# A change to a kernel

A Trainium2 kernel in raw Bass. Each change is traced through the code before it is run; then its result is given, and at the end why.

## The inputs

From the reference program:

~~~python
kernel_name = 'mk_flamingo_gated_d4_seqx_r4_5fc337'
~~~

The reference program's inputs, by name, type and shape:

~~~text
x: float32 [4, 512, 512]
ctx_512: float32 [4, 512, 128]
g_xattn: float32 [4]
g_ffn: float32 [4]
L0_xattn_W_k: float32 [128, 128]
L0_xattn_b_k: float32 [128]
L0_xattn_ln_gamma: float32 [512]
L0_xattn_ln_beta: float32 [512]
L0_ffn_W_syn: float32 [2048, 512]
L0_ffn_b_syn: float32 [2048]
L0_ffn_W_out: float32 [512, 2048]
L0_ffn_b_out: float32 [512]
L0_ffn_gamma: float32 [512]
L0_ffn_beta: float32 [512]
L1_xattn_Wq: float32 [128, 128]
L1_xattn_Wk: float32 [128, 128]
L1_xattn_gamma_raw: float32 []
L1_ffn_weight: float32 [512, 512]
L1_ffn_scale_weight: float32 [512]
L1_ffn_bias: float32 [512]
L2_xattn_Wq: float32 [2048, 512]
L2_xattn_w_kc_q: float32 [16, 128, 384]
L2_xattn_w_kc_kv: float32 [16, 128, 128]
L2_xattn_W_qr: float32 [16, 384, 64]
L2_xattn_W_kr: float32 [16, 128, 64]
L2_xattn_Wo: float32 [512, 2048]
L2_ffn_select_weight: float32 [8, 512, 8]
L2_ffn_select_mean_diff: float32 [8, 512]
L2_ffn_imp_center: float32 [8]
L2_ffn_imp_slope: float32 [8]
L2_ffn_lora_update: float32 [8, 512, 8]
L2_ffn_lora_degen: float32 [8, 512, 8]
L2_ffn_bias_w: float32 [8, 512]
L2_ffn_debias_w: float32 [8, 512]
L3_xattn_Wq: float32 [512, 512]
L3_xattn_Wkv_expand: float32 [1024, 128]
L3_xattn_Wout: float32 [512, 512]
L3_ffn_gate_w: float32 [2, 512]
L3_ffn_w_gate: float32 [2, 2048, 512]
L3_ffn_w_up: float32 [2, 2048, 512]
L3_ffn_w_down: float32 [2, 512, 2048]
~~~

## The kernel

This version passes the check below. Parts that the changes do not touch are left out, as marked.

~~~python
import math
from contextlib import ExitStack
import numpy as np
import concourse.bass as bass
from concourse import mybir
F32 = mybir.dt.float32
F32R = mybir.dt.float32r
ALU = mybir.AluOpType
ACT = mybir.ActivationFunctionType
AX = mybir.AxisListType
P = 128
B, S, D, DC = 4, 512, 512, 128
TILES = B * S // P
TB = S // P
C = D // P
HID = 2048
HC = HID // P
A_WORDS = 3 * B * S + 3 * DC + 1 + 11 * S + 16
BANK = 512
LN_EPS = 1e-5
class InOrder:
    def __init__(self, eng, sem):
        self.eng, self.sem, self.base, self.n = eng, sem, 0, 0
    def __call__(self, instruction):
        self.n += 1
        instruction.then_inc(self.sem, 1)
        self.eng.wait_ge(self.sem, self.base + self.n)
    def later(self, instruction):
        self.n += 1
        instruction.then_inc(self.sem, 1)
    def enter(self, i, per):
        outer = (self.base, self.n)
        self.base, self.n = self.base + self.n + i * per, 0
        return outer
    def leave(self, outer, turns, per):
        assert self.n == per, f"{self.sem}: {self.n} steps a turn, not {per}"
        self.base, self.n = outer[0], outer[1] + turns * per
def program(nc, inp, out, stages=8):
    ctx = ExitStack()
    with ctx:
        sems = {}
        def sem(name):
            if name not in sems:
                sems[name] = ctx.enter_context(nc.semaphore(name))
            return sems[name]
        def sb(name, shape, dt=F32, where=ctx):
            return where.enter_context(nc.sbuf_tensor(name, shape, dt))
        ps = ctx.enter_context(nc.psum_tensor("ps", [P, 8, BANK], F32))
        X = sb("X", [P, TILES, D])
        tg = sb("tg", [P, 8])
        ident = sb("ident", [P, P])
        ones = sb("ones", [P, P])
        minus_half = sb("minus_half", [P, TB])
        xn = sb("xn", [P, TB, D])
        xT_hi = sb("xT_hi", [P, C, S], F32R)
        xT_lo = sb("xT_lo", [P, C, S], F32R)
        ln_stats = sb("ln_stats", [P, TB, 6])
        ln_mv = sb("ln_mv", [P, TB, 2])
        ln_var = sb("ln_var", [P, TB])
        ln_rstd = sb("ln_rstd", [P, TB])
        abs_sums = sb("abs_sums", [P, 2 * B])
        def mm3(pe, o, l_hi, l_lo, r_hi, r_lo, start, stop):
            pe.matmul(o, l_hi, r_hi, start=start, stop=False)
            pe.matmul(o, l_hi, r_lo, start=False, stop=False)
            return pe.matmul(o, l_lo, r_hi, start=False, stop=stop)
        def plain(eng):
            eng.sem_inc(sem("plain"), 1)
        def end_stage(eng, n):
            eng.drain().then_inc(sem("stage_done"), 1)
            eng.wait_ge(sem("stage_done"), 4 * (n + 1))
        def ln_turn(s, i):
            return B * "abcdefgh".index(s) + i
        def norm_vector(dve, k, s, i, X=X):
            for j in range(TB):
                k(dve.bn_stats(ln_stats[:, j, :], X[:, i * TB + j, :]))
            for j in range(TB):
                plain(dve)
                k(dve.bn_aggr(ln_mv[:, j, :], ln_stats[:, j, :]))
            dve.tensor_scalar(ln_var[:, :], ln_mv[:, :, 1], LN_EPS, None, ALU.add).then_inc(sem("ln_var"), 1)
            dve.wait_ge(sem("ln_rstd"), ln_turn(s, i) + 1)
            for j in range(TB):
                dve.tensor_scalar(xn[:, j, :], X[:, i * TB + j, :], ln_mv[:, j, 0:1], ln_rstd[:, j:j + 1],
                                  ALU.subtract, ALU.mult).then_inc(sem("ln_xn"), 1)
            dve.wait_ge(sem("ln_xn"), TB * (ln_turn(s, i) + 1))
            for j in range(TB):
                dve.wait_ge(sem("ln_xT_hi"), TB * ln_turn(s, i) + j + 1)
                q = slice(j * P, (j + 1) * P)
                dve.tensor_tensor(xT_lo[:, :, q], ps[:, j % 2, :].rearrange("p (c t) -> p c t", c=C),
                                  xT_hi[:, :, q].bitcast(F32), ALU.subtract).then_inc(sem("ln_xT"), 1)
            dve.wait_ge(sem("ln_xT"), TB * (ln_turn(s, i) + 1))
        def norm_pool(pool, s, i):
            pool.wait_ge(sem("ln_var"), ln_turn(s, i) + 1)
            pool.tensor_tensor(ln_rstd[:, :], ln_var[:, :], minus_half[:, :], ALU.pow).then_inc(sem("ln_rstd"), 1)
        def norm_tensor(pe, s, i):
            for j in range(TB):
                pe.wait_ge(sem("ln_xn"), TB * ln_turn(s, i) + j + 1)
                if j >= 2:
                    pe.wait_ge(sem("ln_xT"), TB * ln_turn(s, i) + j - 1)
                for c in range(C):
                    t = pe.transpose(ps[:, j % 2, c * P:(c + 1) * P], xn[:, j, c * P:(c + 1) * P], ident[:, :])
                t.then_inc(sem("ln_xT_ps"), 1)
            pe.wait_ge(sem("ln_xT"), TB * (ln_turn(s, i) + 1))
        def norm_scalar(act, s, i):
            for j in range(TB):
                act.wait_ge(sem("ln_xT_ps"), TB * ln_turn(s, i) + j + 1)
                act.activation(xT_hi[:, :, j * P:(j + 1) * P], ps[:, j % 2, :].rearrange("p (c t) -> p c t", c=C),
                               ACT.Copy).then_inc(sem("ln_xT_hi"), 1)
        def search_turn(s, i):
            return (B * "bc".index(s) + i) * (ROUNDS + 1)
        def search_round(s, i):
            return (B * "bc".index(s) + i) * ROUNDS
        def search_vector(dve, k, i, data, junk, low, step, other, cand, cnt, take, kth):
            mine, theirs = slice(0, 2), slice(2, 4)
            for v in (low, step, cand):
                k.later(dve.tensor_scalar(v[:, theirs], v[:, theirs], -1.0, None, ALU.mult))
            dve.wait_ge(k.sem, k.base + k.n)
            dve.sem_inc(sem("search_set"), 1)
            plain(dve)
            with dve.Fori(0, ROUNDS // 2) as r:
                outer = k.enter(r, 2 * SEARCH_STEPS)
                for now, then in ((step, other), (other, step)):
                    k.later(dve.tensor_scalar(then[:, mine], now[:, mine], 0.5, None, ALU.mult))
                    for j in (0, 1):
                        k(dve.tensor_scalar(junk, data[:, j, :], cand[:, j:j + 1], 0.0, ALU.is_ge, ALU.add, accum_out=cnt[:, j:j + 1]))
                    k(dve.scalar_tensor_tensor(take[:, mine], cnt[:, mine], float(kth), now[:, mine], ALU.is_ge, ALU.mult))
                    k(dve.tensor_tensor(low[:, mine], low[:, mine], take[:, mine], ALU.add))
                    k(dve.tensor_tensor(cand[:, mine], low[:, mine], then[:, mine], ALU.add))
                k.leave(outer, ROUNDS // 2, 2 * SEARCH_STEPS)
        def search_vector_end(dve, k, s, i, low):
            dve.wait_ge(sem("search_try"), search_turn(s, i + 1))
            k(dve.tensor_scalar(low[:, 2:4], low[:, 2:4], -1.0, None, ALU.mult))
        def search_pool(pool, k, s, i, low, step, cand, cnt, take, kth, n):
            theirs = slice(2, 4)
# ... lines 134 to 136 left out
            with pool.Fori(0, ROUNDS) as r:
# ... lines 138 to 140 left out
                plain(pool)
                k(pool.tensor_scalar(take, cnt, float(2 * kth - n), None, ALU.is_ge))
                k(pool.tensor_tensor(take, take, step, ALU.mult))
                k.later(pool.tensor_tensor(low, low, take, ALU.add))
                k(pool.tensor_scalar(step, step, 0.5, None, ALU.mult))
                pool.tensor_tensor(cand, low, step, ALU.add).then_inc(sem("search_try"), 1)
                k.leave(outer, ROUNDS, 4)
        def search_scalar(act, s, i, data, junk, cand, cnt):
            with act.Fori(0, ROUNDS) as r:
                act.wait_ge(sem("search_try"), search_turn(s, i) + r + 1)
                t = search_round(s, i) + r
                for j in (2, 3):
                    act.activation(junk, data[:, j, :], ACT.Sign, bias=cand[:, j:j + 1], accum_out=cnt[:, j:j + 1])\
                        .then_inc(sem("search_count"), 1)
                    act.wait_ge(sem("search_count"), 2 * t + j - 1)
        stack = {}
        def mem(stage):
            stack[stage] = ExitStack()
            return lambda name, shape, dt=F32: sb(name, shape, dt, stack[stage])
        m = mem("A")
        a_ctxT = m("a_ctxT", [P, B * S])
# ... lines 162 to 172 left out
        a_st = m("a_st", [P, 16])
        m("a_pad", [P, C * HID + 2 * HID - A_WORDS])
        b_raw_syn, b_raw_out = m("b_raw_syn", [P, C * HID]), m("b_raw_out", [P, C * HID])
        stack["A"].close()
        m = mem("B")
        b_tsyn = m("b_tsyn", [P, C, HID], F32R)
        b_junk = m("b_junk", [P, 2, HID], mybir.dt.bfloat16)
        b_bsyn = m("b_bsyn", [P, HID])
        b_tout = m("b_tout", [P, HC, D], F32R)
        b_z = m("b_z", [P, TB, HID])
        b_y = m("b_y", [P, D])
        b_hT_hi, b_hT_lo = m("b_hT_hi", [P, HC, P], F32R), m("b_hT_lo", [P, HC, P], F32R)
        b_rows = m("b_rows", [P, 3, D])
        b_st = m("b_st", [P, 16])
        b_tk = m("b_tk", [P, 8, TB])
        stack["B"].close()
        b_weights = [w[:, :, :].rearrange("p a n -> p (a n)") for w in (b_tsyn, b_tout)]
        b_raw = [w[:, :] for w in (b_raw_syn, b_raw_out)]
        b_hT = [(b_hT_hi, b_hT_lo), tuple(w[:, :, :].rearrange("p c (a t) -> p (c a) t", t=P) for w in (xT_hi, xT_lo))]
        b_tmp = b_junk[:, :, :].rearrange("p a n -> p (a n)")
# ... lines 193 to 229 left out
        e_qkw_kept = nc.dram_tensor("e_qkw_kept", (E_HEADS // 2, P, 2, E_QKW), F32, kind="Internal").ap()
        e_g_kept = nc.dram_tensor("e_g_kept", (E_HEADS // 2, P, 2, 2 * D), F32, kind="Internal").ap()
# ... lines 232 to 279 left out
        def _(sp):
# ... lines 281 to 291 left out
            if stages > 1:
                for dst, src in zip(b_raw, (inp["wsynT"], inp["woutT"])):
                    sp.dma_start(dst, src).then_inc(sem("b_in"), 16)
            if stages > 1:
                sp.wait_ge(sem("stage_done"), 4)
# ... lines 297 to 338 left out
            if stages > 6:
# ... lines 340 to 344 left out
                with sp.Fori(0, B) as i:
                    sp.wait_ge(sem("g_ctx_used"), i + 1)
                    sp.dma_start(g_ctxT[:, :], inp["ctxT"][:, bass.ts(i, S)]).then_inc(sem("g_ctx_in"), 16)
            if stages > 7:
                sp.wait_ge(sem("stage_done"), 28)
# ... lines 350 to 362 left out
        def _(pool):
            k = InOrder(pool, sem("pool_steps"))
            k(pool.memset(ident[:, :], 0.0))
            k(pool.memset(ones[:, :], 1.0))
            k(pool.memset(minus_half[:, :], -0.5))
            pool.affine_select(out=ident[:, :], in_=ident[:, :], compare_op=ALU.not_equal, fill=1.0, base=0,
# ... lines 369 to 375 left out
            if stages > 1:
                with pool.Fori(0, B) as i:
                    o = k.enter(i, 4 * ROUNDS)
                    norm_pool(pool, "b", i)
                    search_pool(pool, k, "b", i, *(b_tk[:, r, :] for r in (0, 1, 3, 4, 5)), SYN_K, HID)
                    k.leave(o, B, 4 * ROUNDS)
                    for j in range(TB):
                        pool.wait_ge(sem("b_y_var"), i * TB + j + 1)
                        pool.tensor_tensor(b_st[:, 8:9], b_st[:, 7:8], minus_half[:, 0:1], ALU.pow).then_inc(sem("b_y_rstd"), 1)
                end_stage(pool, 1)
            for n, name in enumerate("cdefgh", 2):
# ... lines 387 to 459 left out
                def e_qk_scalar(turn, d):
                    u = d % 2
                    for w in range(2):
                        act.wait_ge(sem("qk_ps"), QK_AHEAD + turn * E_BODY + d * 2 + w + 1)
                        act.activation(e_qk_hi[:, u, w, :], ps[:, 2 + w, :], ACT.Copy).then_inc(sem("qk_hi"), 1)
                def e_exp_scalar(h, a, t):
                    act.wait_ge(sem("score_max"), h * TB + t + 1)
                    act.activation(e_p[:, a, t, :], ps[:, t % 2, :], ACT.Exp, bias=e_st[:, a, t:t + 1],
                                   accum_out=e_st[:, a, 4 + t:5 + t]).then_inc(sem("exp"), 1)
                def e_head_scalar(turn, hh, tail=False):
                    h = turn * E_BODY + hh
                    for what, t in E_STEPS:
                        if what == "scores" and not (tail and hh == E_BODY - 1):
                            e_exp_scalar(h + 1, (hh + 1) % 2, t)
                        if what == "turned":
                            act.wait_ge(sem("pT_ps"), h * TB + t + 1)
                            act.activation(e_pT_hi[:, t, :], ps[:, 2 + t % 2, :], ACT.Copy).then_inc(sem("pT_hi"), 1)
                    if hh % 2 == 0 and not (tail and hh == E_BODY - 2):
                        e_qk_scalar(turn, hh // 2 + 1)
                    act.wait_ge(sem("head_ps"), h + 1)
                    act.activation(e_cT_hi[:, hh % 2, :], ps[:, 1, :], ACT.Copy).then_inc(sem("head_hi"), 1)
# ... lines 481 to 534 left out
                def g_qk_scalar(n, g):
                    act.wait_ge(sem("scores_ps"), TB * (G_HEADS_BEFORE + n * 4))
                    act.activation(g_qk_hi[:, 0, :], g_qT[:, g, :], ACT.Copy).then_inc(sem("qk_hi"), 1)
                    act.activation(g_qk_hi[:, 1, :], g_kT[:, g, :], ACT.Copy).then_inc(sem("qk_hi"), 1)
                def g_v_scalar(n):
                    act.wait_ge(sem("g_v_ps"), n + 1)
                    act.activation(g_v_hi[:, :, :], ps[:, 6, :].rearrange("p (t d) -> p t d", t=TB), ACT.Copy).then_inc(sem("g_v_hi"), 1)
                def g_exp_scalar(h, hh):
                    for t in range(TB):
                        act.wait_ge(sem("score_max"), h * TB + t + 1)
                        act.activation(g_p[:, t, 0:(t + 1) * P], ps[:, t, 0:(t + 1) * P], ACT.Exp, bias=g_st[:, hh % 2, t:t + 1],
                                       accum_out=g_st[:, hh % 2, 4 + t:5 + t]).then_inc(sem("exp"), 1)
# ... lines 547 to 581 left out
                def h_gu_scalar(m_, u):
                    n = 2 * m_ + u
                    act.wait_ge(sem(f"h_gu_in{u}"), 16 * (m_ + 1))
                    act.wait_ge(sem("h_gu_ps"), n + 1)
                    act.activation(h_w_hi[:, u, 0:2 * D], h_w[:, u, 0:2 * D], ACT.Copy).then_inc(sem("h_gu_hi"), 1)
                def h_d_scalar(m_, u):
                    n = 2 * m_ + u
                    act.wait_ge(sem(f"h_d_in{u}"), 16 * (m_ + 1))
                    act.wait_ge(sem("h_down"), n + 1)
                    act.activation(h_w_hi[:, u, 2 * D:], h_w[:, u, 2 * D:], ACT.Copy).then_inc(sem("h_d_hi"), 1)
                def h_hidden_scalar(n, u):
                    act.wait_ge(sem("h_gu_ps"), n + 3)
                    act.activation(h_sg[:, u, :], ps[:, u, :], ACT.Silu).then_inc(sem("h_sg"), 1)
                    act.wait_ge(sem("h_h"), n + 3)
                    act.activation(h_h_hi[:, u, :], h_h[:, u, :], ACT.Copy).then_inc(sem("h_h_hi"), 1)
                with act.Fori(0, B) as i:
                    h_gu_scalar(i * HC, 0)
                    h_gu_scalar(i * HC, 1)
                    h_d_scalar(i * HC, 0)
                    norm_scalar(act, "h", i)
                    act.wait_ge(sem("h_logit"), i + 1)
                    act.activation(h_l[:, 2, :, :], h_l[:, 1, :, :], ACT.Exp).then_inc(sem("h_le"), 1)
                    with act.Fori(0, HC - 1) as f:
                        m_ = i * HC + f
                        h_hidden_scalar(2 * m_, 0)
                        h_gu_scalar(m_ + 1, 0)
                        h_d_scalar(m_, 1)
                        h_hidden_scalar(2 * m_ + 1, 1)
                        h_gu_scalar(m_ + 1, 1)
                        h_d_scalar(m_ + 1, 0)
                    last = (i + 1) * HC - 1
                    h_hidden_scalar(2 * last, 0)
                    h_d_scalar(last, 1)
                    h_hidden_scalar(2 * last + 1, 1)
                end_stage(act, 7)
        @block.vector
        def _(dve):
            k = InOrder(dve, sem("dve_steps"))
            dve.wait_ge(sem("x_in"), 48)
            dve.wait_ge(sem("consts"), 1)
            dve.wait_ge(sem("tg"), 1)
            dve.wait_ge(sem("weights_hi"), HI_BEFORE["a"] + 2)
            k(dve.tensor_tensor(a_ctx_lo[:, :], a_ctxT[:, :], a_ctx_hi[:, :].bitcast(F32), ALU.subtract))
            dve.tensor_tensor(a_wk_lo[:, :], a_wk[:, :], a_wk_hi[:, :].bitcast(F32), ALU.subtract).then_inc(sem("weights"), 1)
            dve.wait_ge(sem("weights"), READY["a"])
            with dve.Fori(0, B) as i:
                per = 2 * TB + TB * 9
                o = k.enter(i, per)
                norm_vector(dve, k, "a", i)
                dve.wait_ge(sem("a_kvT_hi"), i + 1)
                dve.tensor_tensor(a_kvT_lo[:, :], a_kvT[:, :], a_kvT_hi[:, :].bitcast(F32), ALU.subtract).then_inc(sem("a_kvT"), 1)
                dve.wait_ge(sem("a_kv_hi"), i + 1)
                dve.tensor_tensor(a_kv_lo[:, :, :], ps[:, 3, :].rearrange("p (t d) -> p t d", t=TB),
                                  a_kv_hi[:, :, :].bitcast(F32), ALU.subtract).then_inc(sem("a_kv"), 1)
                dve.wait_ge(sem("a_oT_hi"), i + 1)
                dve.tensor_tensor(a_oT_lo[:, :], ps[:, 4, :], a_oT_hi[:, :].bitcast(F32), ALU.subtract).then_inc(sem("a_oT"), 1)
                for j in range(TB):
                    n = i * TB + j
                    sim = ps[:, 5 + j % 2, :]
                    dve.wait_ge(sem("a_sim_ps"), n + 1)
                    k(dve.bn_stats(a_st[:, 0:6], sim))
                    plain(dve)
                    k(dve.bn_aggr(a_st[:, 11:13], a_st[:, 0:6]))
                    dve.tensor_scalar(a_st[:, 7:8], a_st[:, 12:13], float(D) ** -1, 1e-6, ALU.mult, ALU.add).then_inc(sem("a_sim_var"), 1)
                    dve.wait_ge(sem("a_sim_rstd"), n + 1)
                    k(dve.tensor_scalar(a_st[:, 13:14], a_st[:, 8:9], float(D) ** -0.5, None, ALU.mult))
                    dve.tensor_scalar(a_sim[:, :], sim, a_st[:, 11:12], a_st[:, 13:14], ALU.subtract, ALU.mult)\
                        .then_inc(sem("a_sim_used"), 1)
                    dve.wait_ge(sem("a_sim_used"), n + 1)
                    k(dve.tensor_tensor(a_sim[:, :], a_sim[:, :], a_gamma[:, :], ALU.mult))
                    k(dve.tensor_tensor(a_sim[:, :], a_sim[:, :], a_beta[:, :], ALU.add))
                    k(dve.tensor_reduce(a_st[:, 6:7], a_sim[:, :], AX.X, ALU.max))
                    dve.tensor_scalar(a_st[:, 9:10], a_st[:, 6:7], -1.0, None, ALU.mult).then_inc(sem("a_max"), 1)
                    dve.wait_ge(sem("a_exp"), n + 1)
                    k(dve.reciprocal(a_st[:, 14:15], a_st[:, 10:11]))
                    k(dve.tensor_tensor(a_st[:, 15:16], a_st[:, 14:15], tg[:, 0:1], ALU.mult))
                    k(dve.scalar_tensor_tensor(X[:, n, :], a_exp[:, :], a_st[:, 15:16], X[:, n, :], ALU.mult, ALU.add))
                if stages > 1:
                    dve.wait_ge(sem("b_in"), 32)
                    for w in range(2):
                        dve.tensor_reduce(abs_sums[:, bass.ds(i + w * B, 1)], b_raw[w][:, bass.ts(i, HID)], AX.X, ALU.add,
                                           apply_absolute_value=True).then_inc(sem("b_abs"), 1)
                k.leave(o, B, per)
            end_stage(dve, 0)
            if stages > 1:
                dve.wait_ge(sem("b_abs"), 2 * B)
                for w in range(2):
                    dve.tensor_reduce(b_st[:, w:w + 1], abs_sums[:, w * B:(w + 1) * B], AX.X, ALU.add).then_inc(sem("b_abs"), 1)
                dve.wait_ge(sem("b_abs_ps"), 1)
                for w, (dst, raw) in enumerate(zip(b_weights, b_raw)):
                    k(dve.tensor_scalar(b_st[:, 2 + w:3 + w], ps[:, 2, w:w + 1], 1.0 / (HID * D), None, ALU.mult))
                    k(dve.tensor_scalar(b_st[:, 4:5], b_st[:, 2 + w:3 + w], 1e-8, 0.5, ALU.add, ALU.mult))
                    k(dve.tensor_scalar(b_st[:, 5:6], b_st[:, 4:5], -1.0, None, ALU.mult))
                    for h in range(2):
                        half = slice(h * 2 * HID, (h + 1) * 2 * HID)
                        k(dve.tensor_scalar(b_tmp, raw[:, half], b_st[:, 5:6], None, ALU.is_lt))
                        k(dve.scalar_tensor_tensor(dst[:, half], raw[:, half], b_st[:, 4:5], b_tmp, ALU.is_gt, ALU.subtract))
                dve.wait_ge(sem("b_rows_in"), 64)
                k(dve.tensor_scalar(b_rows[:, 1:3, :], b_rows[:, 1:3, :], tg[:, 4:5], None, ALU.mult))
                dve.sem_inc(sem("weights"), 1)
                with dve.Fori(0, B) as i:
                    per = 2 * TB + TB + 3 + 3 + ROUNDS * SEARCH_STEPS + 1 + TB + TB * 7
                    o = k.enter(i, per)
                    norm_vector(dve, k, "b", i)
                    for j in range(TB):
                        for q in range(4):
                            n = (i * TB + j) * 4 + q
                            dve.wait_ge(sem("b_z_ps"), n + 1)
                            dve.scalar_tensor_tensor(b_z[:, j, q * BANK:(q + 1) * BANK], ps[:, 4 + q, :], b_st[:, 2:3],
                                                     b_bsyn[:, q * BANK:(q + 1) * BANK], ALU.mult, ALU.add).then_inc(sem("b_z_used"), 1)
                    low, step, other, cand, cnt, take = (b_tk[:, r, :] for r in range(6))
                    dve.wait_ge(sem("b_z_used"), 16 * (i + 1))
                    for j in range(TB):
                        k(dve.tensor_reduce(step[:, j:j + 1], b_z[:, j, :], AX.X, ALU.max))
                    k(dve.tensor_scalar(step, step, 0.0, 0.5, ALU.max, ALU.mult))
                    k(dve.memset(low, 0.0))
                    k(dve.tensor_copy(cand, step))
                    search_vector(dve, k, i, b_z, b_junk[:, 0, :], low, step, other, cand, cnt, take, SYN_K)
                    search_vector_end(dve, k, "b", i, low)
                    for j in range(TB):
                        k(dve.scalar_tensor_tensor(b_z[:, j, :], b_z[:, j, :], low[:, j:j + 1], b_z[:, j, :], ALU.is_ge, ALU.mult))
                        dve.sem_inc(sem("b_h"), 1)
                    def b_hT_vector(j):
                        n = i * TB + j
                        for q in range(4):
                            hi, lo = (w[:, 4 * q:4 * q + 4, :] for w in b_hT[j % 2])
                            dve.wait_ge(sem("b_hT_hi"), n * 4 + q + 1)
                            dve.tensor_tensor(lo, ps[:, q, :].rearrange("p (c t) -> p c t", c=4), hi.bitcast(F32), ALU.subtract)\
                                .then_inc(sem("b_hT"), 1)
                    b_hT_vector(0)
                    for j in range(TB):
                        n = i * TB + j
                        if j + 1 < TB:
                            b_hT_vector(j + 1)
                        dve.wait_ge(sem("b_y_ps"), n + 1)
                        dve.scalar_tensor_tensor(b_y[:, :], ps[:, 4 + j % 2, :], b_st[:, 3:4], xn[:, j, :], ALU.mult, ALU.add)\
                            .then_inc(sem("b_y_used"), 1)
                        dve.wait_ge(sem("b_y_used"), n + 1)
                        k(dve.tensor_tensor(b_y[:, :], b_y[:, :], b_rows[:, 0, :], ALU.add))
                        k(dve.bn_stats(b_st[:, 9:15], b_y[:, :]))
                        plain(dve)
                        k(dve.bn_aggr(b_st[:, 4:6], b_st[:, 9:15]))
                        dve.tensor_scalar(b_st[:, 7:8], b_st[:, 5:6], LN_EPS, None, ALU.add).then_inc(sem("b_y_var"), 1)
                        dve.wait_ge(sem("b_y_rstd"), n + 1)
                        k(dve.tensor_scalar(b_y[:, :], b_y[:, :], b_st[:, 4:5], b_st[:, 8:9], ALU.subtract, ALU.mult))
                        k(dve.tensor_tensor(b_y[:, :], b_y[:, :], b_rows[:, 1, :], ALU.mult))
                        k(dve.tensor_tensor(b_y[:, :], b_y[:, :], b_rows[:, 2, :], ALU.add))
                        k(dve.tensor_tensor(X[:, n, :], X[:, n, :], b_y[:, :], ALU.add))
                    k.leave(o, B, per)
                end_stage(dve, 1)
            if stages > 2:
                dve.wait_ge(sem("c_in"), 48)
                dve.wait_ge(sem("weights_hi"), HI_BEFORE["c"] + 2)
                k(dve.tensor_tensor(c_ctx_lo[:, :], c_ctxT[:, :], c_ctx_hi[:, :].bitcast(F32), ALU.subtract))
                dve.tensor_tensor(c_w_lo[:, :, :], c_w[:, :, :], c_w_hi[:, :, :].bitcast(F32), ALU.subtract).then_inc(sem("weights"), 1)
                dve.wait_ge(sem("c_g"), 1)
                k(dve.tensor_scalar(c_g[:, 1:2], c_g[:, 1:2], 1.0, None, ALU.add))
                k(dve.reciprocal(c_g[:, 1:2], c_g[:, 1:2]))
                k(dve.tensor_scalar(c_g[:, 2:3], c_g[:, 1:2], -1.0, 1.0, ALU.mult, ALU.add))
                k(dve.tensor_tensor(c_g[:, 2:3], c_g[:, 2:3], tg[:, 1:2], ALU.mult))
                k(dve.tensor_scalar(c_g[:, 3:4], c_g[:, 1:2], 0.5, None, ALU.mult))
                k(dve.tensor_tensor(c_g[:, 3:4], c_g[:, 3:4], tg[:, 1:2], ALU.mult))
                with dve.Fori(0, B) as i:
# ... lines 745 to 753 left out
                    for j in range(TB):
                        k(dve.tensor_reduce(step[:, j:j + 1], c_sim[:, j, :], AX.X, ALU.max))
                        k(dve.tensor_reduce(low[:, j:j + 1], c_sim[:, j, :], AX.X, ALU.min))
                    k(dve.tensor_tensor(step, step, low, ALU.subtract))
                    k(dve.tensor_scalar(step, step, 0.5, None, ALU.mult))
                    k(dve.tensor_tensor(cand, low, step, ALU.add))
                    search_vector(dve, k, i, c_sim, c_junk[:, 0, :], low, step, other, cand, cnt, take, SIM_K)
                    search_vector_end(dve, k, "c", i, low)
                    dve.wait_ge(sem("c_e"), TB * (i + 1))
                    for j in range(TB):
                        k(dve.tensor_scalar(c_a[:, j, :], c_a[:, j, :], 1.0, None, ALU.add))
                        k(dve.reciprocal(c_a[:, j, :], c_a[:, j, :]))
                        k(dve.scalar_tensor_tensor(c_a[:, j, :], c_sim[:, j, :], low[:, j:j + 1], c_a[:, j, :], ALU.is_ge, ALU.mult))
# ... lines 767 to 776 left out
            if stages > 3:
                dve.wait_ge(sem("d_in"), 48)
                for c in range(C):
                    dve.tensor_tensor(d_w[:, c, :], d_w[:, c, :], d_rows[:, 0, :], ALU.mult).then_inc(sem("d_ws"), 1)
                k(dve.tensor_scalar(d_rows[:, 1, :], d_rows[:, 1, :], tg[:, 5:6], None, ALU.mult))
                dve.wait_ge(sem("weights_hi"), HI_BEFORE["d"] + 1)
                dve.tensor_tensor(d_w_lo[:, :, :], d_w[:, :, :], d_w_hi[:, :, :].bitcast(F32), ALU.subtract).then_inc(sem("weights"), 1)
# ... lines 784 to 796 left out
            if stages > 4:
                dve.wait_ge(sem("e_tables"), 32)
                dve.memset(e_zero[:, :].bitcast(F32), 0.0).then_inc(sem("e_zero"), 1)
                def e_qk_vector(turn, d):
                    u = d % 2
                    for w in range(2):
                        dve.wait_ge(sem("qk_hi"), turn * E_BODY + d * 2 + w + 1)
                        dve.tensor_tensor(e_qk_lo[:, u, w, :], ps[:, 2 + w, :], e_qk_hi[:, u, w, :].bitcast(F32), ALU.subtract)\
                            .then_inc(sem("qk"), 1)
                def e_max_vector(h, a, t):
                    dve.wait_ge(sem("scores_ps"), h * TB + t + 1)
                    dve.tensor_reduce(e_st[:, a, t:t + 1], ps[:, t % 2, :], AX.X, ALU.max, negate=True).then_inc(sem("score_max"), 1)
                def e_scale_vector(h, a):
                    dve.wait_ge(sem("exp"), TB * (h + 1))
                    k(dve.reciprocal(e_st[:, a, 8:12], e_st[:, a, 4:8]))
                    for t in range(TB):
                        dve.tensor_scalar(e_p[:, a, t, :], e_p[:, a, t, :], e_st[:, a, 8 + t:9 + t], None, ALU.mult).then_inc(sem("e_p"), 1)
                def e_head_vector(turn, hh, tail=False):
                    h = turn * E_BODY + hh
# ... lines 816 to 884 left out
            if stages > 5:
# ... lines 886 to 891 left out
                with dve.Fori(0, B) as i:
# ... lines 893 to 903 left out
                    score, pri = f_g[:, 2, :, :], f_g[:, 3, :, :]
                    k(dve.tensor_reduce(score, f_sq[:, :, :].rearrange("p t (n s) -> p t n s", n=8), AX.X, ALU.add))
                    dve.wait_ge(sem("f_xx"), TB * (i + 1))
                    for j in range(TB):
                        k(dve.tensor_scalar(f_a[:, j, P:F_N], f_a[:, j, P:F_N], f_xx[:, j:j + 1], None, ALU.add))
                    k(dve.reciprocal(f_g[:, 4, :, :], f_a[:, :, P:F_N]))
                    k(dve.tensor_tensor(score, score, f_g[:, 4, :, :], ALU.mult))
# ... lines 911 to 916 left out
                    gate = f_g[:, 1, :, :]
                    k(dve.tensor_scalar(gate, gate, 1.0, None, ALU.add))
                    k(dve.reciprocal(gate, gate))
                    top = f_s[:, 0, :]
                    k(dve.tensor_reduce(top, gate, AX.X, ALU.max))
                    k(dve.tensor_tensor(pri, gate, top.unsqueeze(2).broadcast_to([P, TB, 8]), ALU.is_ge))
                    for j in range(TB):
                        k(dve.tensor_tensor(pri[:, j, :], pri[:, j, :], f_rows[:, 2, :], ALU.mult))
                    k(dve.tensor_reduce(f_s[:, 1, :], pri, AX.X, ALU.max))
                    hot = f_m[:, :, 64:72]
                    k(dve.tensor_tensor(hot, pri, f_s[:, 1, :].unsqueeze(2).broadcast_to([P, TB, 8]), ALU.is_equal))
                    for j in range(TB):
                        dve.tensor_tensor(f_m[:, j, 0:64].rearrange("p (n h) -> p n h", n=8),
                                          f_a[:, j, 64:P].rearrange("p (n h) -> p n h", n=8),
                                          hot[:, j, :].unsqueeze(2).broadcast_to([P, 8, 8]), ALU.mult).then_inc(sem("f_m"), 1)
                    k(dve.tensor_scalar(f_s[:, 2, :], top, tg[:, 6:7], None, ALU.mult))
                    k(dve.tensor_scalar(f_s[:, 3, :], f_s[:, 2, :], -1.0, tg[:, 6:7], ALU.mult, ALU.add))
                    dve.wait_ge(sem("f_mT_hi"), i + 1)
# ... lines 935 to 944 left out
            if stages > 6:
# ... lines 946 to 951 left out
                def g_qk_vector(n, g):
                    for w, src in enumerate((g_qT, g_kT)):
                        dve.wait_ge(sem("qk_hi"), G_HEADS_BEFORE + n * 2 + w + 1)
                        dve.tensor_tensor(g_qk_lo[:, w, :], src[:, g, :], g_qk_hi[:, w, :].bitcast(F32), ALU.subtract).then_inc(sem("qk"), 1)
                def g_v_vector(n):
                    dve.wait_ge(sem("g_v_hi"), n + 1)
                    dve.tensor_tensor(g_v_lo[:, :, :], ps[:, 6, :].rearrange("p (t d) -> p t d", t=TB), g_v_hi[:, :, :].bitcast(F32), ALU.subtract)\
                        .then_inc(sem("g_v"), 1)
                def g_diag_vector(h, hh):
                    dve.wait_ge(sem("exp"), (h + 1) * TB)
                    k(dve.reciprocal(g_st[:, hh % 2, 4:8], g_st[:, hh % 2, 4:8]))
                    for t in range(TB):
                        dve.tensor_scalar(g_diag[:, t, :], ident[:, :], g_st[:, hh % 2, 4 + t:5 + t], None, ALU.mult).then_inc(sem("g_diag"), 1)
                def g_max_vector(h, hh):
                    for t in range(TB):
                        dve.wait_ge(sem("scores_ps"), h * TB + t + 1)
                        dve.tensor_reduce(g_st[:, hh % 2, t:t + 1], ps[:, t, 0:(t + 1) * P], AX.X, ALU.max, negate=True).then_inc(sem("score_max"), 1)
                def g_heads_vector(n, g, tail):
                    for hh in range(4):
# ... lines 971 to 1010 left out
            if stages > 7:
# ... lines 1012 to 1014 left out
                def h_gu_vector(n, u):
                    dve.wait_ge(sem("h_gu_hi"), n + 1)
                    dve.tensor_tensor(h_w_lo[:, u, 0:2 * D], h_w[:, u, 0:2 * D], h_w_hi[:, u, 0:2 * D].bitcast(F32), ALU.subtract)\
                        .then_inc(sem("h_gu_used"), 1)
                def h_d_vector(n, u):
                    dve.wait_ge(sem("h_d_hi"), n + 1)
                    dve.tensor_tensor(h_w_lo[:, u, 2 * D:], h_w[:, u, 2 * D:], h_w_hi[:, u, 2 * D:].bitcast(F32), ALU.subtract)\
                        .then_inc(sem("h_d_used"), 1)
                def h_hidden_vector(n, u, e):
                    dve.wait_ge(sem("h_sg"), n + 1)
                    k(dve.tensor_tensor(h_sg[:, u, :], ps[:, 2 + u, :], h_sg[:, u, :], ALU.mult))
                    dve.tensor_tensor(h_h[:, u, :], h_sg[:, u, :], h_gain[:, e, :], ALU.mult).then_inc(sem("h_h"), 1)
                    dve.wait_ge(sem("h_h_hi"), n + 1)
                    dve.tensor_tensor(h_h_lo[:, u, :], h_h[:, u, :], h_h_hi[:, u, :].bitcast(F32), ALU.subtract).then_inc(sem("h_h_lo"), 1)
                with dve.Fori(0, B) as i:
# ... lines 1030 to 1037 left out
                    k(dve.tensor_copy(h_l[:, 0, :, :], ps[:, 0, 0:2 * TB].rearrange("p (t e) -> p t e", t=TB)))
                    k(dve.tensor_reduce(h_s[:, 0, :], h_l[:, 0, :, :], AX.X, ALU.max))
                    dve.tensor_tensor(h_l[:, 1, :, :], h_l[:, 0, :, :], h_s[:, 0, :].unsqueeze(2).broadcast_to([P, TB, 2]), ALU.subtract)\
                        .then_inc(sem("h_logit"), 1)
                    dve.wait_ge(sem("h_le"), i + 1)
                    ee = h_l[:, 2, :, :]
                    k(dve.tensor_reduce(h_s[:, 1, :], ee, AX.X, ALU.add))
                    k(dve.reciprocal(h_s[:, 1, :], h_s[:, 1, :]))
                    k(dve.tensor_tensor(h_l[:, 3, :, :], ee, h_s[:, 1, :].unsqueeze(2).broadcast_to([P, TB, 2]), ALU.mult))
                    p0, p1 = h_l[:, 3, :, 0], h_l[:, 3, :, 1]
                    k(dve.tensor_tensor(h_l[:, 4, :, 1], p1, p0, ALU.is_gt))
                    k(dve.tensor_scalar(h_l[:, 4, :, 0], h_l[:, 4, :, 1], -1.0, 1.0, ALU.mult, ALU.add))
                    k(dve.tensor_tensor(h_l[:, 5, :, :], h_l[:, 4, :, :], h_l[:, 3, :, :], ALU.mult))
                    k(dve.tensor_scalar(h_l[:, 5, :, :], h_l[:, 5, :, :], tg[:, 7:8], None, ALU.mult))
                    for n in range(2 * TB):
                        e, j = n // TB, n % TB
                        t = dve.tensor_scalar(h_diag[:, e, j * P:(j + 1) * P], ident[:, :], h_l[:, 5, j, e:e + 1], None, ALU.mult)
                        k(t) if n < 2 * TB - 1 else t.then_inc(sem("h_diag"), 1)
                    dve.wait_ge(sem("h_gain_ps"), i + 1)
                    dve.tensor_copy(h_gain[:, :, :], ps[:, 2:4, :]).then_inc(sem("h_gain"), 1)
                    dve.wait_ge(sem("h_gain"), i + 1)
                    for e in range(2):
                        turns = HC // 2 - e
                        plain(dve)
                        with dve.Fori(0, turns) as f:
                            o2 = k.enter(f, 2)
                            n = first + e * HC + 2 * f
                            h_hidden_vector(n, 0, e)
                            h_gu_vector(n + 2, 0)
                            h_d_vector(n + 1, 1)
                            h_hidden_vector(n + 1, 1, e)
                            h_gu_vector(n + 3, 1)
                            h_d_vector(n + 2, 0)
                        k.leave(o2, turns, 2)
                    last = first + 2 * HC - 2
                    h_hidden_vector(last, 0, 1)
                    h_d_vector(last + 1, 1)
                    h_hidden_vector(last + 1, 1, 1)
                    dve.wait_ge(sem("h_y_ps"), i + 1)
                    for j in range(TB):
                        n = i * TB + j
                        dve.tensor_tensor(X[:, n, :], ps[:, 4 + j, :], X[:, n, :], ALU.add).then_inc(sem("h_y_used"), 1)
                    dve.wait_ge(sem("h_y_used"), TB * (i + 1))
                    k.leave(o, B, per)
                end_stage(dve, 7)
        @block.tensor
        def _(pe):
            pe.wait_ge(sem("consts"), 1)
            pe.wait_ge(sem("weights"), READY["a"])
            with pe.Fori(0, B) as i:
                norm_tensor(pe, "a", i)
                mm3(pe, ps[:, 2, :], a_wk_hi[:, :], a_wk_lo[:, :], a_ctx_hi[:, bass.ts(i, S)], a_ctx_lo[:, bass.ts(i, S)],
                    True, True).then_inc(sem("a_kvT_ps"), 1)
                pe.wait_ge(sem("a_kvT"), i + 1)
                for j in range(TB):
                    t = pe.transpose(ps[:, 3, j * P:(j + 1) * P], a_kvT[:, j * P:(j + 1) * P], ident[:, :])
                t.then_inc(sem("a_kv_ps"), 1)
                pe.wait_ge(sem("a_kv"), i + 1)
                for j in range(TB):
                    t = mm3(pe, ps[:, 4, :], a_kv_hi[:, j, :], a_kv_lo[:, j, :], xT_hi[:, j, :], xT_lo[:, j, :], j == 0, j == TB - 1)
                t.then_inc(sem("a_oT_ps"), 1)
                pe.wait_ge(sem("a_oT"), i + 1)
                for j in range(TB):
                    if j >= 2:
                        pe.wait_ge(sem("a_sim_used"), i * TB + j - 1)
                    q = slice(j * P, (j + 1) * P)
                    mm3(pe, ps[:, 5 + j % 2, :], a_oT_hi[:, q], a_oT_lo[:, q], a_kvT_hi[:, :], a_kvT_lo[:, :], True, True)\
                        .then_inc(sem("a_sim_ps"), 1)
            end_stage(pe, 0)
            if stages > 1:
                pe.wait_ge(sem("b_abs"), 2 * B + 2)
                pe.matmul(ps[:, 2, 0:2], ones[:, :], b_st[:, 0:2], start=True, stop=True).then_inc(sem("b_abs_ps"), 1)
                pe.wait_ge(sem("weights"), READY["b"])
                with pe.Fori(0, B) as i:
                    norm_tensor(pe, "b", i)
                    for j in range(TB):
                        for q in range(4):
                            n = (i * TB + j) * 4 + q
                            if j >= 1:
                                pe.wait_ge(sem("b_z_used"), n - 3)
                            for c in range(C):
                                for part in (xT_hi, xT_lo):
                                    t = pe.matmul(ps[:, 4 + q, :], part[:, c, j * P:(j + 1) * P], b_tsyn[:, c, q * BANK:(q + 1) * BANK],
                                                  start=(c == 0 and part is xT_hi), stop=(c == C - 1 and part is xT_lo))
                            t.then_inc(sem("b_z_ps"), 1)
                    def b_turn_tensor(j):
                        n = i * TB + j
                        pe.wait_ge(sem("b_h"), n + 1)
                        if j:
                            pe.wait_ge(sem("b_hT"), 4 * n)
                        for q in range(4):
                            for c in range(4):
                                t = pe.transpose(ps[:, q, c * P:(c + 1) * P], b_z[:, j, (4 * q + c) * P:(4 * q + c + 1) * P], ident[:, :])
                            t.then_inc(sem("b_hT_ps"), 1)
                    b_turn_tensor(0)
                    for j in range(TB):
                        n = i * TB + j
                        if j + 1 < TB:
                            b_turn_tensor(j + 1)
                        pe.wait_ge(sem("b_hT"), 4 * (n + 1))
                        if j >= 2:
                            pe.wait_ge(sem("b_y_used"), n - 1)
                        hi, lo = b_hT[j % 2]
                        for c in range(HC):
                            pe.matmul(ps[:, 4 + j % 2, :], hi[:, c, :], b_tout[:, c, :], start=c == 0, stop=False)
                            t = pe.matmul(ps[:, 4 + j % 2, :], lo[:, c, :], b_tout[:, c, :], start=False, stop=c == HC - 1)
                        t.then_inc(sem("b_y_ps"), 1)
                    pe.wait_ge(sem("b_y_used"), TB * (i + 1))
                end_stage(pe, 1)
            if stages > 2:
                pe.wait_ge(sem("weights"), READY["c"])
                with pe.Fori(0, B) as i:
                    norm_tensor(pe, "c", i)
                    for w in range(2):
                        mm3(pe, ps[:, 2 + w, :], c_w_hi[:, w, :], c_w_lo[:, w, :], c_ctx_hi[:, bass.ts(i, S)],
                            c_ctx_lo[:, bass.ts(i, S)], True, True).then_inc(sem("c_qk_ps"), 1)
                    pe.wait_ge(sem("c_qk"), 2 * (i + 1))
                    for j in range(TB):
                        if j >= 2:
                            pe.wait_ge(sem("c_sim"), i * TB + j - 1)
                        q = slice(j * P, (j + 1) * P)
                        mm3(pe, ps[:, 4 + j % 2, :], c_qk_hi[:, 0, q], c_qk_lo[:, 0, q], c_qk_hi[:, 1, :], c_qk_lo[:, 1, :],
                            True, True).then_inc(sem("c_sim_ps"), 1)
                    pe.wait_ge(sem("c_A"), i + 1)
                    for j in range(TB):
                        if j >= 2:
                            pe.wait_ge(sem("c_AT_used"), i * TB + j - 1)
                        for c in range(TB):
                            t = pe.transpose(ps[:, 6 + j % 2, c * P:(c + 1) * P], c_a[:, c, j * P:(j + 1) * P], ident[:, :])
                        t.then_inc(sem("c_AT_ps"), 1)
                    pe.wait_ge(sem("c_AT_used"), TB * (i + 1))
                end_stage(pe, 2)
            if stages > 3:
                pe.wait_ge(sem("weights"), READY["d"])
                with pe.Fori(0, B) as i:
                    norm_tensor(pe, "d", i)
                    for j in range(TB):
# ... lines 1175 to 1183 left out
            if stages > 4:
                def e_qk_tensor(turn, d, h=None):
                    u = d % 2
                    if h is not None:
                        pe.wait_ge(sem("pT"), h * TB + TB - 1)
                    pe.wait_ge(sem(f"e_qkw_in{u}"), 16 * (turn + d // 2 + 1))
# ... lines 1190 to 1193 left out
                    t.then_inc(sem("qk_ps"), 1)
                    if h is not None:
                        pe.wait_ge(sem("pT"), h * TB + TB)
                    t = mm3(pe, ps[:, 3, :], w[0][:, 4 * P:5 * P], w[1][:, 4 * P:5 * P], e_kT_hi[:, :], e_kT_lo[:, :], True, True)
                    t.then_inc(sem("qk_ps"), 1)
                def e_scores_tensor(h, a, u, t_, first=False):
                    r, q = slice(a * E_R, (a + 1) * E_R), slice(t_ * P, (t_ + 1) * P)
                    if t_ >= 2 or not first:
                        pe.wait_ge(sem("exp"), h * TB + t_ - 1)
                    mm3(pe, ps[:, t_ % 2, :], e_qk_hi[r, u, 0, q], e_qk_lo[r, u, 0, q], e_qk_hi[r, u, 1, :], e_qk_lo[r, u, 1, :], True, True)\
                        .then_inc(sem("scores_ps"), 1)
# ... lines 1205 to 1217 left out
                def e_head_tensor(turn, hh, tail=False, first=False):
# ... lines 1219 to 1222 left out
                    for what, c in E_STEPS:
                        if what == "scores" and more:
                            if c == 1:
                                pe.wait_ge(sem("head_out"), h) if not first else None
                            e_scores_tensor(h + 1, (hh + 1) % 2, (hh + 1) // 2 % 2, c)
                        if what == "turned":
# ... lines 1229 to 1290 left out
            if stages > 5:
                pe.wait_ge(sem("weights"), READY["f"])
                for c in range(C):
                    t = pe.matmul(ps[:, 2, 0:F_N], ones[:, :], f_q[:, c, :], start=c == 0, stop=c == C - 1)
                t.then_inc(sem("f_const_ps"), 1)
                with pe.Fori(0, B) as i:
# ... lines 1297 to 1316 left out
            if stages > 6:
                pe.wait_ge(sem("weights"), READY["g"])
                def g_scores_tensor(h, hh):
                    r = slice(hh * G_HD, (hh + 1) * G_HD)
                    for t_ in range(TB):
                        pe.wait_ge(sem("exp"), h * TB + t_ - TB + 1)
                        q, w = slice(t_ * P, (t_ + 1) * P), (t_ + 1) * P
                        mm3(pe, ps[:, t_, 0:w], g_qk_hi[r, 0, q], g_qk_lo[r, 0, q], g_qk_hi[r, 1, 0:w], g_qk_lo[r, 1, 0:w], True, False)
                        pe.matmul(ps[:, t_, q], g_ident_r[:, :], g_mask_r[:, :], start=False, stop=True).then_inc(sem("scores_ps"), 1)
                def g_v_tensor(n, g):
                    for t_ in range(TB):
                        q, col = slice(t_ * P, (t_ + 1) * P), bass.ds(g * P + D, P)
                        t = mm3(pe, ps[:, 6, q], g_ctx_hi[:, q], g_ctx_lo[:, q], g_wkv_hi[:, col], g_wkv_lo[:, col], True, True)
                    t.then_inc(sem("g_v_ps"), 1)
# ... lines 1331 to 1385 left out
            if stages > 7:
                pe.wait_ge(sem("weights"), READY["h"])
                pe.wait_ge(sem("h_zero"), 1)
                def h_gate_up(n, u):
                    pe.wait_ge(sem("h_gu_used"), n + 3)
                    pe.wait_ge(sem("h_h"), n + 1)
                    for w in range(2):
                        for c in range(C):
                            q = slice(w * D + c * P, w * D + (c + 1) * P)
                            t = mm3(pe, ps[:, 2 * w + u, :], h_w_hi[:, u, q], h_w_lo[:, u, q], xT_hi[:, c, :], xT_lo[:, c, :], c == 0, c == C - 1)
                    t.then_inc(sem("h_gu_ps"), 1)
                def h_down(n, u):
                    pe.wait_ge(sem("h_d_used"), n + 3)
                    pe.wait_ge(sem("h_h_lo"), n + 1)
                    for j in range(TB):
                        q = slice(j * P, (j + 1) * P)
                        for a, b in ((h_h_hi, h_w_hi), (h_h_hi, h_w_lo), (h_h_lo, h_w_hi)):
                            t = pe.matmul(ps[:, 4 + j, :], a[:, u, q], b[:, u, 2 * D:], start=False, stop=False, skip_group_check=True)
                    t.then_inc(sem("h_down"), 1)
                with pe.Fori(0, B) as i:
# ... lines 1406 to 1415 left out
                    for e in range(2):
                        t = pe.matmul(ps[:, 2 + e, :], ones[:, :], h_diag[:, e, :], start=True, stop=True)
                    t.then_inc(sem("h_gain_ps"), 1)
                    pe.wait_ge(sem("h_gain"), i + 1)
# ... lines 1420 to 1437 left out
NEG = -1.0e30
HI_BEFORE = {"a": 0, "c": 2, "d": 4, "f": 5, "g": 7, "h": 12}
READY = {stage: n + 1 for n, stage in enumerate("abcdfgh")}
E_HEADS, E_R, E_CQ = 16, 64, 384
E_CUTS = np.cumsum([0, E_CQ, 3 * E_R, D, DC, D]).tolist()
E_RAW = E_CUTS[-1]
E_QKW = C * P + P
E_BODY = 4
E_VECTOR_STEPS = [('scores', 0), ('turned', 0), ('scores', 1), ('turned', 1), ('scores', 2), ('scores', 3), ('turned', 2), ('turned', 3)]
E_STEPS = (("scores", 0), ("turned", 0), ("turned", 1), ("scores", 1), ("out", (0, 1)), ("scores", 2), ("turned", 2),
           ("out", (2,)), ("scores", 3), ("turned", 3), ("out", (3,)))
QK_AHEAD = 3
E_TURNS = E_HEADS // E_BODY
F_N, F_K = 136, 72
G_HD = 32
G_HEADS_BEFORE = B * E_HEADS
G_SCALE = float(1.0 / np.sqrt(np.float32(32)))
H_BLOB = 3 * D
SYN_K = max(1, int(HID * (1.0 - 0.9)))
ROUNDS = 26
SEARCH_STEPS = 6
SIM_K = max(1, int(S * 0.3))
# ... lines 1460 to 1462 left out
    def cut(a):
        return f(a.reshape(a.shape[0] // P, P, a.shape[1]).transpose(1, 0, 2))
# ... lines 1465 to 1484 left out
def rope():
    inv = (1.0 / np.float32(10000.0) ** (np.arange(0, DC, 2, dtype=np.float32) / np.float32(DC))).astype(np.float32)
    freqs = np.arange(S, dtype=np.float32)[:, None] * inv[None, :]
    sin, cos = (np.repeat(t(freqs).astype(np.float32), 2, axis=-1) for t in (np.sin, np.cos))
    sin = np.concatenate([-sin[:, :DC // 2], sin[:, DC // 2:]], 1)
    return {n: np.ascontiguousarray(t.reshape(TB, P, DC).transpose(1, 0, 2)) for n, t in (("cos", cos), ("sin", sin))}
def heads(v):
    h = E_HEADS
    kcq = v["L2_xattn_w_kc_q"].transpose(0, 2, 1).reshape(h, 3, P, P).transpose(0, 2, 1, 3).reshape(h, P, -1)
    wqr = v["L2_xattn_W_qr"].reshape(h, 3, P, E_R).transpose(0, 2, 1, 3).reshape(h, P, -1)
    wq = v["L2_xattn_Wq"].reshape(h, P, D)
    wkv = v["L2_xattn_w_kc_kv"]
    wo = v["L2_xattn_Wo"].T.reshape(h, P, D)
    a = np.concatenate([kcq, wqr, wq, wkv, wo], 2)
    return np.ascontiguousarray(a.reshape(h // 2, 2, P, -1).transpose(0, 2, 1, 3))
def select_ffn(v, cut):
    sw, up = (v[n].transpose(1, 0, 2) for n in ("L2_ffn_select_weight", "L2_ffn_lora_update"))
    mean, deb = v["L2_ffn_select_mean_diff"].T, v["L2_ffn_debias_w"].T
    w = np.concatenate([sw.reshape(D, 64), up.reshape(D, 64), mean], 1)
    q = np.concatenate([np.repeat(mean, 8, 1), np.repeat(deb, 8, 1), mean], 1)
    d = np.concatenate([v["L2_ffn_lora_degen"].transpose(0, 2, 1).reshape(64, D), v["L2_ffn_bias_w"]], 0)
    return {"l2_fw": cut(w), "l2_fq": cut(q), "l2_fd": np.ascontiguousarray(d),
            "l2_center": v["L2_ffn_imp_center"], "l2_slope": v["L2_ffn_imp_slope"],
            "order": np.arange(8, 0, -1).astype(np.float32)}
def experts(v):
    g, u = (v[n].reshape(2, HC, P, C, P).transpose(0, 1, 4, 3, 2).reshape(2, HC, P, D) for n in ("L3_ffn_w_gate", "L3_ffn_w_up"))
    d = v["L3_ffn_w_down"].transpose(0, 2, 1).reshape(2, HC, P, D)
    return np.ascontiguousarray(np.concatenate([g, u, d], 3)).reshape(2 * HC, P, H_BLOB)
def kernel(**inputs):
    import concourse.bacc as _bacc
    from concourse.bass_utils import run_bass_kernel_spmd as _run
    nc = _bacc.Bacc("TRN2", target_bir_lowering=False, num_devices=1)
    arrays = {f"in_{name}": a for name, a in layout({k: np.asarray(a) for k, a in inputs.items()}).items()}
    args = {name[3:]: nc.dram_tensor(name, a.shape, mybir.dt.from_np(a.dtype), kind="ExternalInput").ap()
            for name, a in arrays.items()}
    out = nc.dram_tensor("out_0", (P, TILES, D), F32, kind="ExternalOutput").ap()
    program(nc, args, out)
    r = _run(nc, [arrays], core_ids=[0])
    return np.ascontiguousarray(r.results[0]["out_0"].transpose(1, 0, 2)).reshape(B, S, D)
~~~

## The check

Each version is built for the chip and then run in the instruction-level simulator with its race detector on. The run must end, and the outputs must be finite and agree with the reference within bounds. A version can fail by a data race, a semaphore race, a deadlock, NaN or inf, wrong values, a read of memory that it has not written, or a refusal by the build. The simulator fills memory that was never written with NaN and refuses most reads of bytes that still belong to an earlier tile.

## Change 1, to the kernel above

~~~diff
--- before.py
+++ after.py
@@ -58,7 +58,6 @@
         ln_mv = sb("ln_mv", [P, TB, 2])
         ln_var = sb("ln_var", [P, TB])
         ln_rstd = sb("ln_rstd", [P, TB])
-        abs_sums = sb("abs_sums", [P, 2 * B])
         def mm3(pe, o, l_hi, l_lo, r_hi, r_lo, start, stop):
             pe.matmul(o, l_hi, r_hi, start=start, stop=False)
             pe.matmul(o, l_hi, r_lo, start=False, stop=False)
@@ -656,20 +655,15 @@
                     k(dve.reciprocal(a_st[:, 14:15], a_st[:, 10:11]))
                     k(dve.tensor_tensor(a_st[:, 15:16], a_st[:, 14:15], tg[:, 0:1], ALU.mult))
                     k(dve.scalar_tensor_tensor(X[:, n, :], a_exp[:, :], a_st[:, 15:16], X[:, n, :], ALU.mult, ALU.add))
-                if stages > 1:
-                    dve.wait_ge(sem("b_in"), 32)
-                    for w in range(2):
-                        dve.tensor_reduce(abs_sums[:, bass.ds(i + w * B, 1)], b_raw[w][:, bass.ts(i, HID)], AX.X, ALU.add,
-                                           apply_absolute_value=True).then_inc(sem("b_abs"), 1)
                 k.leave(o, B, per)
             end_stage(dve, 0)
             if stages > 1:
-                dve.wait_ge(sem("b_abs"), 2 * B)
                 for w in range(2):
-                    dve.tensor_reduce(b_st[:, w:w + 1], abs_sums[:, w * B:(w + 1) * B], AX.X, ALU.add).then_inc(sem("b_abs"), 1)
-                dve.wait_ge(sem("b_abs_ps"), 1)
+                    dve.wait_ge(sem("b_in"), 32)
+                    dve.tensor_reduce(b_st[:, w:w + 1], b_raw[w], AX.X, ALU.add, apply_absolute_value=True).then_inc(sem("b_abs"), 1)
                 for w, (dst, raw) in enumerate(zip(b_weights, b_raw)):
-                    k(dve.tensor_scalar(b_st[:, 2 + w:3 + w], ps[:, 2, w:w + 1], 1.0 / (HID * D), None, ALU.mult))
+                    dve.wait_ge(sem("b_abs_ps"), w + 1)
+                    k(dve.tensor_scalar(b_st[:, 2 + w:3 + w], ps[:, 2 + w, 0:1], 1.0 / (HID * D), None, ALU.mult))
                     k(dve.tensor_scalar(b_st[:, 4:5], b_st[:, 2 + w:3 + w], 1e-8, 0.5, ALU.add, ALU.mult))
                     k(dve.tensor_scalar(b_st[:, 5:6], b_st[:, 4:5], -1.0, None, ALU.mult))
                     for h in range(2):
@@ -1105,8 +1099,9 @@
                         .then_inc(sem("a_sim_ps"), 1)
             end_stage(pe, 0)
             if stages > 1:
-                pe.wait_ge(sem("b_abs"), 2 * B + 2)
-                pe.matmul(ps[:, 2, 0:2], ones[:, :], b_st[:, 0:2], start=True, stop=True).then_inc(sem("b_abs_ps"), 1)
+                for w in range(2):
+                    pe.wait_ge(sem("b_abs"), w + 1)
+                    pe.matmul(ps[:, 2 + w, 0:1], ones[:, :], b_st[:, w:w + 1], start=True, stop=True).then_inc(sem("b_abs_ps"), 1)
                 pe.wait_ge(sem("weights"), READY["b"])
                 with pe.Fori(0, B) as i:
                     norm_tensor(pe, "b", i)
~~~

### Trace

**Step 1. The hunks.**
- Hunk 1 removes `abs_sums`, `[P, 2 * B]` F32, 8 words or 32 bytes per partition, from the outer SBUF allocations.
- Hunk 2a removes from DVE's stage A loop the wait on `b_in` and two per-turn reductions of `b_raw[w][:, bass.ts(i, HID)]`, with their `b_abs` increments.
- Hunk 2b: after `end_stage(dve, 0)`, DVE reduces each whole `b_raw[w]` into `b_st[:, w:w + 1]`, incrementing `b_abs`. The `2 * B` wait and the reductions over `abs_sums` go. The one `b_abs_ps` wait becomes `w + 1` inside the quantising loop, and the PSUM operand becomes `ps[:, 2 + w, 0:1]`.
- Hunk 3: PE has two waits on `b_abs` (1, then 2) and two one-column matmuls, into banks 2 and 3, each incrementing `b_abs_ps`.

**Step 2. Does the removed buffer leave a user, or move an overlay?** Both printed users of `abs_sums` are in hunk 2 and are removed. The arena shifts down by 32 bytes. Relative positions matter because `b_raw` overlays stage B tensors. A is padded to about `C * HID + 2 * HID` = 8192 + 4096 = 12288 words. So `b_raw_syn` is about words 12288 to 20480 of the arena, and `b_raw_out` is about 20480 to 28672. In B, `b_tsyn` is 0 to 8192, `b_junk` (2 x 2048 bf16) is 2048 words to 10240, and `b_bsyn` runs to 12288. Then `b_tout` reaches 20480, `b_z` 28672, `b_y` 29184, the two `b_hT` tensors 33280, and `b_rows` 34816, where `b_st` starts. A common shift of 32 bytes keeps these relations, and the total shrinks.

**Step 3. Is `b_st` safe to write at its new time?** It lies above word 34816, outside both raw tensors. Its first write was after `end_stage(dve, 0)` before and still is. `end_stage` waits for `4 * (n + 1)` = 4, one drain from each of four engines, so no stage A compute access is outstanding. The reduction therefore does not overwrite its own input.

**Step 4. Is `b_raw` complete when read?** The sp code issues two DMAs with `.then_inc(sem("b_in"), 16)`. `dve.wait_ge(sem("b_in"), 32)` needs both full increments, so the first trip already waits for both tensors. At w=1 the same wait is already met. An intermediate value is never relied on, which is the hazard the Trainium skill's DMA page warns of. The sp instructions after its wait for stage_done 4 are partly left out. The printed `b_bsyn` slot and `b_rows` slot do not intersect the raw words, and the quantising code read raw at this later time already.

**Step 5. Do the removed stage A instructions take an ordering with them?** Neighbours in the loop were `k(dve.scalar_tensor_tensor(X[:, n, :], ...))` and `k.leave(o, B, per)`. The removed reductions incremented `b_abs`, not `dve_steps`. The count is 2*TB = 8 in `norm_vector` plus nine k calls per j: bn_stats, bn_aggr, rstd scaling, gamma, beta, max, reciprocal, gate, X update. That is 8 + 36 = 44 = `per`. The assertion in `leave` holds. The X update is itself followed by a wait. The `b_in` wait is reinstated before the new reads.

**Step 6. Semaphore values of `b_abs`.** Before: 2 per turn over 4 turns gave 8, then two more gave 10, and PE waited for `2 * B + 2` = 10. Now the only printed increments are the two reductions: 0 to 1 at w=0, 1 to 2 at w=1. PE waits for 1 and then 2. Could the w=1 reduction meet the wait for 1 before w=0 finishes? Both are VectorE engine instructions, and the PSUM page of the Trainium skill describes that queue as strict FIFO with attached updates firing at completion; its VectorE page adds the start-to-start drain between operations. Value 1 thus stands for `b_st[:, 0:1]`, value 2 for `b_st[:, 1:2]`. No wait for the old value 8 or 10 remains in the printed code.

**Step 7. PE matmuls and banks.** At w=0, `ps[:, 2, 0:1]` receives ones.T @ `b_st[:, 0:1]`; at w=1, `ps[:, 3, 0:1]` receives the other. Shapes: K=128, M=128, N=1, all F32, output one column inside one bank. `start=True` clears only the bank it writes, so bank 3's clear cannot affect bank 2. Stage A left both banks used by PE, ACT and DVE, all finished by the stage barrier. `ones` was written by Pool long before, under the `consts` wait.

**Step 8. Does a bank collision arise?** DVE reads bank 2 after `b_abs_ps` reaches 1, possibly while PE writes bank 3. These are different banks, which the PSUM page of the Trainium skill reports as clean. DVE reads bank 3 only after value 2. The matmuls complete in program order, so value 1 belongs to bank 2 and 2 to bank 3. Had both columns stayed in bank 2, DVE's first read could have met the second matmul; `2 + w` avoids that. Later PE writes of banks 2 and 3 begin in `b_turn_tensor`, after `b_h`, and PE first waits for `READY["b"]` = 2, which DVE adds with `dve.sem_inc(sem("weights"), 1)` after both k-waited reads.

**Step 9. Does DVE overwrite something still being reduced?** DVE has no direct wait on its own `b_abs`. At w=0 it writes columns 2, 4 and 5 of `b_st`, `b_tmp` in `b_junk`, and `b_tsyn`: none overlaps raw or columns 0 and 1. So the w=1 reduction, even if unordered by a semaphore there, touches other bytes. At w=1 it writes `b_tout`, which is the memory of `b_raw_syn`. The w=0 reduction of that memory is ordered through `b_abs` 1, the matmul and `b_abs_ps`; the w=0 quantising reads are each followed by a k wait. `b_z` over `b_raw_out` comes after the last k wait.

**Step 10. Deadlock?** DVE issues both reductions without waiting on PE, PE answers with two increments, and DVE then waits 1 and 2. There is no cycle.

**Step 11. Values.** The column `ps[:, 2 + w, 0:1]` holds the total for w on every partition, matching the scale `1.0 / (HID * D)` with 128 x 8192 = 1048576 = HID * D weights. `apply_absolute_value=True` is kept. Could the summation order matter? One 8192-element sum replaces four of 2048 plus one of 4. The relative change is of fp32 rounding size, so at most a few of about a million weights could cross the half-mean threshold, each a small contribution to an output later normalised. A slight risk remains there, since the bounds are not printed.

**Step 12. Forecast.** No fault was found. The riskiest new access is DVE's read of bank 2 while PE may write its second sum; it is closed by `ps[:, 2 + w, 0:1]` in the matmul together with the wait for `w + 1`. The overlay of `b_tout` on `b_raw_syn` is closed by the chain through `b_abs_ps`. The version should pass, being only slower in stage A's overlap.

Verdict before the run: it passes the check (chance of passing: 95 in 100).

### Result

The version passed the check.

## Why change 1 passed

A near version failed with a data race:

~~~text
PsumBankConflict: PSUM bank conflict (core 0): PE WRITE(ps) and the earlier DVE READ(ps) both use PSUM bank 2, partitions 0-31, and nothing orders them: the earlier instruction is DVE instruction #277 and engine PE is only synchronized with DVE instructions through #276.
Prior Instruction I-2150 : DVE TensorScalarPtr wait:S[b_abs_ps]>=1 out=[dt.float32@b_st_set+2:[[16, 128], [1, 1]]] in=[dt.float32@ps_set+1024:[[4096, 128], [1, 1]], 0.00000095367431640625] op0=AluOpType.mult reverse0=False op1=AluOpType.bypass reverse1=False apply_transpose=False is_tensor_scalar_addr=False is_scalar_tensor_tensor=False is_tensor_tensor_scan=False negate_second_output=False  update:S[dve_steps]++1
[cut]
~~~

From that version to this one:

~~~diff
--- before.py
+++ after.py
@@ -664,5 +664,5 @@
                 for w, (dst, raw) in enumerate(zip(b_weights, b_raw)):
                     dve.wait_ge(sem("b_abs_ps"), w + 1)
-                    k(dve.tensor_scalar(b_st[:, 2 + w:3 + w], ps[:, 2, w:w + 1], 1.0 / (HID * D), None, ALU.mult))
+                    k(dve.tensor_scalar(b_st[:, 2 + w:3 + w], ps[:, 2 + w, 0:1], 1.0 / (HID * D), None, ALU.mult))
                     k(dve.tensor_scalar(b_st[:, 4:5], b_st[:, 2 + w:3 + w], 1e-8, 0.5, ALU.add, ALU.mult))
                     k(dve.tensor_scalar(b_st[:, 5:6], b_st[:, 4:5], -1.0, None, ALU.mult))
@@ -1102,5 +1102,5 @@
                 for w in range(2):
                     pe.wait_ge(sem("b_abs"), w + 1)
-                    pe.matmul(ps[:, 2, w:w + 1], ones[:, :], b_st[:, w:w + 1], start=True, stop=True).then_inc(sem("b_abs_ps"), 1)
+                    pe.matmul(ps[:, 2 + w, 0:1], ones[:, :], b_st[:, w:w + 1], start=True, stop=True).then_inc(sem("b_abs_ps"), 1)
                 pe.wait_ge(sem("weights"), READY["b"])
                 with pe.Fori(0, B) as i:
~~~

The place most likely to break was the PSUM hand-over. DVE now reads the first sum after `b_abs_ps` reaches 1, while nothing makes PE hold back its second matmul, which waits only for `b_abs` to reach 2. In the near version both matmuls wrote bank 2, through `ps[:, 2, w:w + 1]`. The message names DVE's read, instruction I-2150, which waits for `b_abs_ps` at 1, and a PE write to bank 2 that nothing orders after it; that write is the w=1 matmul, likely, as its line is cut.

Different columns do not help. The rule comes from the message and from the PSUM page of the Trainium skill: two engines may not use one bank × quadrant at once.

Here `ps[:, 2 + w, 0:1]`, in both the matmul and the DVE read, puts the second sum in bank 3. DVE's bank 3 read waits for `b_abs_ps` at 2. Later PE work waits for `READY["b"]`, which DVE supplies with `dve.sem_inc(sem("weights"), 1)` after both reads.

The earlier kernel was safe in one bank because a single matmul wrote both columns, and DVE waited for it before reading either.

The overlay of `b_tout` on `b_raw_syn` holds too: the w=0 reduction is ordered ahead through `b_abs`, the matmul and `b_abs_ps`, and the w=0 quantising reads by `k`.

On a chip. No chip run of this version is shown, and a pass in the simulator leaves that open.

The trace in hindsight. Step 8 decided it: it saw that two columns of bank 2 would let DVE's first read meet the second matmul, and the near version's message confirms that. Step 7 has one false statement, "both banks used by PE, ACT and DVE": DVE's stage A reads of `ps` are in banks 0, 1, 3, 4, 5 and 6, never 2, since `a_kvT_lo` is computed from the SBUF tensor `a_kvT`; and ACT's stage A lines are left out. The barrier closes the point anyway. The recounts hold: 8 + 36 = 44 for `per`, `b_st` at arena word 34816, `b_abs` ending at 2. The pass settles step 11's rounding doubt for this check's inputs. The slowdown in step 12 is not run.

To carry over. When one matmul and its read are split into a per-item sequence, check that the next item's PE write goes to another PSUM bank than the one VectorE may still be reading, or waits for that read; separate columns of one bank are not enough.
